# A change to a kernel

A Trainium2 kernel in Tile for eight cores. Each change is traced through the code before it is run; then its result is given, and at the end why.

## The inputs

From the reference program:

~~~python
kernel_name = 'mk_seq_preln_d2_jaxref_r8_ab8d63'
~~~

The reference program's inputs, by name, type and shape, before any split over the cores:

~~~text
L0_attn_x: bfloat16 [1, 1024, 256]
L0_attn_Wq: bfloat16 [256, 256]
L0_attn_Wk: bfloat16 [256, 256]
L0_attn_Wv: bfloat16 [256, 256]
L0_attn_Wo: bfloat16 [256, 256]
L0_ffn_w_gate_up: bfloat16 [2048, 256]
L0_ffn_w_down: bfloat16 [256, 1024]
L1_attn_wq: bfloat16 [256, 2048]
L1_attn_wk: bfloat16 [256, 512]
L1_attn_wv: bfloat16 [256, 512]
L1_attn_wo: bfloat16 [2048, 256]
L1_ffn_w_fc: bfloat16 [1024, 256]
L1_ffn_w_proj: bfloat16 [256, 1024]
~~~

## The kernel

This version passes the check below.

~~~python
from contextlib import ExitStack
import numpy as np
import ml_dtypes
from concourse import mybir
import concourse.bass as bass
ACT = mybir.ActivationFunctionType
ALU = mybir.AluOpType
AX = mybir.AxisListType
BF = mybir.dt.bfloat16
F32 = mybir.dt.float32
G = [list(range(8))]
ALL = ("core_a", "core_b", "hbm")
def input_shard_spec():
    return {
        "L0_attn_x": (None, ALL, None),
        "L0_ffn_w_gate_up": (ALL, None),
        "L0_ffn_w_down": (None, ALL),
        "L1_attn_wq": (None, ALL),
        "L1_attn_wk": (None, ALL),
        "L1_attn_wv": (None, ALL),
        "L1_ffn_w_fc": (ALL, None),
        "L1_ffn_w_proj": (None, ALL),
    }
def _bf(a):
    return np.ascontiguousarray(np.asarray(a, np.float32).astype(ml_dtypes.bfloat16))
def _tables():
    t = np.arange(1024, dtype=np.float32)
    fr = (np.float32(10000.0) ** (-np.arange(0, 64, 2, dtype=np.float32) / np.float32(64))).astype(np.float32)
    th = np.outer(fr, t).astype(np.float32)
    cos, sin = np.cos(th), np.sin(th)
    cosT = np.concatenate([cos] * 4, 0)
    sinT = np.concatenate([-sin, sin, -sin, sin], 0)
    kT = np.concatenate([cos, cos, -sin, sin], 0)
    return cosT, sinT, kT
def kernel(tc, ins, outs):
    nc = tc.nc
    out = outs[0]
    V, S, P, T, SP = nc.vector, nc.scalar, nc.gpsimd, nc.tensor, nc.sync
    E = mybir.EngineType
    cos_np, sin_np, ktab_np = _tables()
    tabs_d = nc.inline_tensor(_bf(np.stack([cos_np, sin_np, ktab_np], 1)), name="ropetab")
    consts_np = np.zeros((128, 384), np.float32)
    consts_np[:, 0:128] = np.eye(128)
    consts_np[:, 128:256] = np.triu(np.ones((128, 128)))
    pp = np.arange(128) % 64
    consts_np[:, 256:384] = pp[:, None] == pp[None, :]
    consts_d = nc.inline_tensor(_bf(consts_np), name="constsb")
    with tc.sbuf_pool(name="w", bufs=1) as wp, tc.sbuf_pool(name="rot", bufs=3) as rp, \
         tc.psum_pool(name="psS", bufs=2) as pS, tc.psum_pool(name="psB", bufs=2) as pB, \
         tc.psum_pool(name="psO", bufs=2) as pO, \
         tc.manual_schedule(engines={E.PE, E.Activation, E.DVE, E.Pool, E.SP}), ExitStack() as stack:
        def psS():
            return pS.tile([128, 1024], F32, name="s", tag="s")
        def psB(cols=512, dt=F32):
            return pB.tile([128, cols], dt, name="b", tag="b")
        def psO(cols=512, dt=F32):
            return pO.tile([128, cols], dt, name="o", tag="o")
        def sb(shape, nm, dt=BF):
            return wp.tile(shape, dt, name=nm)
        xs = sb([128, 256], "xs")
        cst = sb([128, 384], "cst")
        wgu, wdn = sb([128, 2, 256], "wgu"), sb([128, 2, 128], "wdn")
        wfc, wpj = sb([128, 256], "wfc"), sb([128, 2, 128], "wpj")
        wq0, wk0, wv0, wo0 = (sb([128, 2, 256], n) for n in ("wq0", "wk0", "wv0", "wo0"))
        wq1, wk1, wv1 = sb([128, 2, 256], "wq1"), sb([128, 2, 64], "wk1"), sb([128, 2, 64], "wv1")
        tabs, wo1 = sb([128, 3, 1024], "tabs"), sb([128, 16, 257], "wo1")
        r2 = lambda n: ins[n].rearrange("(t p) f -> p t f", p=128)
        ident, tri, sel = cst[:, 0:128], cst[:, 128:256], cst[:, 256:384]
        xall, w0a = sb([128, 8, 256], "xall"), sb([128, 8, 772], "w0a")
        xT, w1a = sb([128, 8, 2, 128], "xT"), sb([128, 8, 512], "w1a")
        oT, oa = sb([128, 8, 256], "oT"), sb([128, 8, 256], "oa")
        oka, okb = sb([128, 8, 2], "oka"), sb([128, 2], "okb")
        oT2, oa2 = sb([128, 8, 256], "oT2"), sb([128, 8, 256], "oa2")
        SP.dma_start(out=xs[:], in_=ins["L0_attn_x"][0])
        SP.dma_start(out=cst[:], in_=consts_d[:, :])
        SP.dma_start(out=wgu[:], in_=r2("L0_ffn_w_gate_up"))
        SP.dma_start(out=wdn[:], in_=r2("L0_ffn_w_down"))
        SP.dma_start(out=wfc[:], in_=ins["L1_ffn_w_fc"][:, :])
        SP.dma_start(out=wpj[:], in_=r2("L1_ffn_w_proj"))
        SP.dma_start(out=wk0[:], in_=r2("L0_attn_Wk"))
        SP.dma_start(out=wq0[:], in_=r2("L0_attn_Wq"))
        S.preload_act_table_set("natural_log_exp_and_others")
        e5, e6 = sb([128, 1], "e5", F32), sb([128, 1], "e6", F32)
        onesf = sb([128, 128], "onesf", F32)
        clc = sb([128, 2], "clc", F32)
        CL = float((128.0 - 1e-6) / 128.0)
        junk = sb([128, 512], "junk")
        vS = sb([128, 8, 65], "vS")
        V.memset(junk[:], 0.25)
        V.memset(e5[:], 1e-5)
        V.memset(e6[:], 1e-6)
        V.memset(onesf[:], 1.0)
        V.memset(clc[:, 0:1], CL)
        V.memset(clc[:, 1:2], -CL)
        def warm(n, mk=psS):
            d = mk()
            for _ in range(n):
                T.matmul(d[:, 0:512], lhsT=junk[:, 0:128], rhs=junk[:], start=True, stop=True)
        def stats(src, nm):
            st = sb([128, 6], "st" + nm, F32)
            mv = sb([128, 2], "mv" + nm, F32)
            V.bn_stats(st[:], src)
            V.bn_aggr(mv[:], st[:])
            return mv
        def rstd(var, eps, nm):
            rs = sb([128, 1], "rs" + nm, F32)
            S.activation(rs[:], var, ACT.Ln, bias=eps[:])
            S.activation(rs[:], rs[:], ACT.Exp, scale=-0.5)
            return rs
        def norm(src, nm, eps, want=False):
            mv = stats(src, nm)
            rs = rstd(mv[:, 1:2], eps, nm)
            y = sb([128, 256], "y" + nm)
            V.tensor_scalar(y[:], src, mv[:, 0:1], rs[:], ALU.subtract, ALU.mult)
            return (y, mv) if want else y
        def transp2(src, mk):
            pt = mk(256, BF)
            for i in range(2):
                T.transpose(pt[:, i * 128:(i + 1) * 128], src[:, i * 128:(i + 1) * 128], ident)
            return pt
        two = lambda ap: ap.rearrange("p (n f) -> p n f", n=2)
        warm(7)
        xn = norm(xs[:], "1", e5)
        w0m = sb([128, 772], "w0m")
        gs = sb([128, 2], "gs", F32)
        pw = psB(768, BF)
        for o in range(2):
            for k in range(2):
                T.transpose(pw[:, k * 256 + o * 128:k * 256 + o * 128 + 128], wgu[:, o, k * 128:(k + 1) * 128], ident)
        for k in range(2):
            T.transpose(pw[:, 512 + k * 128:640 + k * 128], wdn[:, k, :], ident)
        S.copy(w0m[:, 0:768], pw[:])
        V.tensor_reduce(gs[:, 0:1], wfc[:], axis=AX.X, op=ALU.add, apply_absolute_value=True)
        V.tensor_reduce(gs[:, 1:2], wpj[:], axis=AX.XY, op=ALU.add, apply_absolute_value=True)
        V.tensor_copy(w0m[:, 768:770], gs[:])
        V.tensor_tensor(w0m[:, 770:772], gs[:], w0m[:, 768:770], ALU.subtract)
        cc = stack.enter_context(tc.collective(replica_groups=G, shared_outs=[xall[:], w0a[:], xT[:], w1a[:], oT[:], oa[:], oka[:], oT2[:], oa2[:]], sems=9))
        sx, sw0, sxT, sw1, soT, soa, sok, soT2, soa2 = cc.sems
        def send(dst, src, sem, repeat):
            return cc.remote_dma_broadcast_einops(dst, src, remote_sem=sem, repeat=repeat)
        n1 = send(xall[:], xn[:], sx, "R p f -> S p R f")
        n2 = send(w0a[:], w0m[:], sw0, "R p f -> S p R f")
        P.memset(vS[:], 1.0)
        onesb, mh = sb([128, 128], "onesb"), sb([128, 1], "mh", F32)
        P.memset(onesb[:], 1.0)
        P.memset(mh[:], -0.5)
        P.memset(okb[:], 1.0)
        cc.wait_inc(sx, n1, acquire=[xall[:]])
        V.memset(wv0[:, 0, 0:1], 0.0)
        SP.dma_start(out=wv0[:], in_=r2("L0_attn_Wv"))
        SP.dma_start(out=wo0[:], in_=r2("L0_attn_Wo"))
        pt = transp2(xn[:], psO)
        xnT = sb([128, 2, 128], "xnT")
        S.copy(xnT[:], two(pt[:]))
        pw2 = psB(512, BF)
        for k in range(2):
            T.transpose(pw2[:, k * 128:(k + 1) * 128], wfc[:, k * 128:(k + 1) * 128], ident)
            T.transpose(pw2[:, 256 + k * 128:384 + k * 128], wpj[:, k, :], ident)
        wT1 = sb([128, 512], "wT1")
        S.copy(wT1[:], pw2[:])
        warm(6)
        Gh, Gl, Th, Tl = (sb([128, 2, 256], n) for n in ("Gh", "Gl", "Th", "Tl"))
        for m in range(2):
            g_ = psB(256)
            for r in range(8):
                T.matmul(g_[:], lhsT=xall[:, r, m * 128:(m + 1) * 128], rhs=xall[:, r, :], start=r == 0, stop=r == 7)
            S.copy(Gh[:, m, :], g_[:])
            V.tensor_tensor(Gl[:, m, :], g_[:], Gh[:, m, :], ALU.subtract)
        sc0 = float(1.0 / np.sqrt(8.0))
        warm(1)
        ts = [psO(256), psO(256)]
        n = 0
        for src in (Gh, Gl):
            for k in range(2):
                for m in range(2):
                    T.matmul(ts[m][:], lhsT=src[:, k, m * 128:(m + 1) * 128], rhs=wk0[:, k, :], start=n == 0, stop=n == 3)
                n += 1
        for m in range(2):
            S.activation(Th[:, m, :], ts[m][:], ACT.Copy, scale=-sc0)
            V.scalar_tensor_tensor(Tl[:, m, :], ts[m][:], -sc0, Th[:, m, :], ALU.mult, ALU.subtract)
        warm(1)
        ss = [psB(256), psB(256)]
        n = 0
        for src in (Th, Tl):
            for k in range(2):
                for m in range(2):
                    T.matmul(ss[m][:], lhsT=wq0[:, k, m * 128:(m + 1) * 128], rhs=src[:, k, :], start=n == 0, stop=n == 3)
                n += 1
        pv = psO(256)
        for f in range(2):
            for k in range(2):
                T.matmul(pv[:, f * 128:(f + 1) * 128], lhsT=wv0[:, k, f * 128:(f + 1) * 128], rhs=xnT[:, k, :], start=k == 0, stop=k == 1)
        vT = sb([128, 2, 128], "vT")
        A, wos, B = (sb([128, 2, 256], n) for n in ("A", "wos", "B"))
        mn, sm, rsm = (sb([128, 2], n, F32) for n in ("mn", "sm", "rsm"))
        for m in range(2):
            V.tensor_reduce(mn[:, m:m + 1], ss[m][:], axis=AX.X, op=ALU.min)
        for m in range(2):
            S.activation(A[:, m, :], ss[m][:], ACT.Exp, bias=mn[:, m:m + 1], scale=-1.0, accum_out=sm[:, m:m + 1])
        S.copy(vT[:], two(pv[:]))
        for m in range(2):
            V.reciprocal(rsm[:, m:m + 1], sm[:, m:m + 1])
            V.tensor_scalar(wos[:, m, :], wo0[:, m, :], rsm[:, m:m + 1], None, ALU.mult)
        warm(4)
        bs = [psB(256), psB(256)]
        for k in range(2):
            for m in range(2):
                T.matmul(bs[m][:], lhsT=A[:, k, m * 128:(m + 1) * 128], rhs=wos[:, k, :], start=k == 0, stop=k == 1)
        S.copy(B[:, 0, :], bs[0][:])
        V.tensor_copy(B[:, 1, :], bs[1][:])
        warm(1)
        p_ = psO(256)
        for k in range(2):
            T.matmul(p_[:], lhsT=vT[:, k, :], rhs=B[:, k, :], start=k == 0, stop=k == 1)
        x1 = sb([128, 256], "x1", F32)
        V.tensor_tensor(x1[:], p_[:], xs[:], ALU.add)
        SP.dma_start(out=wq1[:], in_=r2("L1_attn_wq"))
        SP.dma_start(out=wk1[:], in_=r2("L1_attn_wk"))
        SP.dma_start(out=wv1[:], in_=r2("L1_attn_wv"))
        SP.dma_start(out=tabs[:], in_=tabs_d[:, :, :])
        SP.dma_start(out=wo1[:, :, 0:256], in_=r2("L1_attn_wo"))
        cc.wait_inc(sw0, n2, acquire=[w0a[:]])
        gsum, gam, thr, nthr = (sb([128, 2], n, F32) for n in ("gsum", "gam", "thr", "nthr"))
        x1n = norm(x1[:], "2", e5)
        S.preload_act_table_set("silu_and_others")
        warm(8)
        pt = transp2(x1n[:], psO)
        x1T = sb([128, 2, 128], "x1T")
        V.tensor_copy(x1T[:], two(pt[:]))
        V.tensor_reduce(gsum[:], w0a[:, :, 768:772].rearrange("p r (h t) -> p t r h", h=2), axis=AX.XY, op=ALU.add)
        t3_ = [psS(), psS()]
        gb = [t[:, 0:256] for t in t3_] + [psB(256)[:], psO(256)[:]]
        ub = [t[:, 512:768] for t in t3_] + [psB(256)[:], psO(256)[:]]
        def gu(dst, t, j):
            for k in range(2):
                T.matmul(dst[:, j * 128:(j + 1) * 128], lhsT=w0a[:, t // 2, k * 256 + (t % 2) * 128:k * 256 + (t % 2) * 128 + 128],
                         rhs=x1T[:, k, :], start=k == 0, stop=k == 1)
        sg, h0 = sb([128, 1024], "sg"), sb([128, 1024], "h0")
        for hf in range(4):
            for j in range(2):
                gu(gb[hf], 2 * hf + j, j)
            for j in range(2):
                gu(ub[hf], 8 + 2 * hf + j, j)
            sl = slice(hf * 256, hf * 256 + 256)
            S.activation(sg[:, sl], gb[hf], ACT.Silu)
            V.tensor_tensor(h0[:, sl], ub[hf], sg[:, sl], ALU.mult)
        S.preload_act_table_set("natural_log_exp_and_others")
        pg = psB(2)
        T.matmul(pg[:], lhsT=onesf[:], rhs=gsum[:], start=True, stop=True)
        p_ = psS()[:, 0:256]
        for i in range(8):
            T.matmul(p_, lhsT=h0[:, i * 128:(i + 1) * 128], rhs=w0a[:, i, 512:768], start=i == 0, stop=i == 7)
        V.tensor_scalar(gam[:], pg[:], 1.0 / (1024 * 256), None, ALU.mult)
        V.tensor_scalar(thr[:], gam[:], 1e-6, 0.5, ALU.add, ALU.mult)
        gi2 = sb([128, 2], "gi2", F32)
        V.tensor_tensor(gi2[:], gam[:], gam[:], ALU.mult)
        V.reciprocal(gi2[:], gi2[:])
        V.tensor_scalar(nthr[:], thr[:], -1.0, None, ALU.mult)
        x2 = sb([128, 256], "x2", F32)
        V.tensor_tensor(x2[:], p_, x1[:], ALU.add)
        x2n, mv3 = norm(x2[:], "3", e5, True)
        warm(8)
        pt = transp2(x2n[:], psO)
        x2T = sb([128, 2, 128], "x2T")
        V.tensor_copy(x2T[:], two(pt[:]))
        warm(9)
        w1m, lt = sb([128, 512], "w1m"), sb([128, 512], "lt")
        for i in range(2):
            sl = slice(i * 256, i * 256 + 256)
            V.tensor_scalar(lt[:, sl], wT1[:, sl], nthr[:, i:i + 1], None, ALU.is_lt)
            V.scalar_tensor_tensor(w1m[:, sl], wT1[:, sl], thr[:, i:i + 1], lt[:, sl], ALU.is_gt, ALU.subtract)
        wqs = sb([128, 2, 4, 2, 32], "wqs")
        wqv = wq1[:].rearrange("p k (h a j) -> p k h a j", h=4, a=2)
        wkd = sb([128, 2, 2, 64], "wkd")
        for k in range(2):
            for a in range(2):
                P.tensor_copy(wqs[:, k, :, a, :], wqv[:, k, :, 1 - a, :])
        P.tensor_copy(wkd[:, :, 0], wk1[:])
        for a in range(2):
            P.tensor_copy(wkd[:, :, 1, a * 32:a * 32 + 32], wk1[:, :, (1 - a) * 32:(1 - a) * 32 + 32])
        f1, f2 = sb([128, 16, 128], "f1", F32), sb([128, 16, 64], "f2", F32)
        P.tensor_tensor(f1[:], wo1[:, :, 0:128], wo1[:, :, 128:256], ALU.add)
        P.tensor_tensor(f2[:], f1[:, :, 0:64], f1[:, :, 64:128], ALU.add)
        n3 = send(xT[:], x2T[:], sxT, "R p k f -> S p R k f")
        n4 = send(w1a[:], w1m[:], sw1, "R p f -> S p R f")
        cc.wait_inc(sxT, n3, acquire=[xT[:]])
        x2c = sb([128, 256], "x2c", F32)
        ws = sb([128, 16], "ws", F32)
        qT = sb([128, 4, 2, 256], "qT")
        kT = sb([128, 1024], "kT")
        aT = sb([128, 8, 2, 128], "aT")
        wq_f = [wq1[:].rearrange("p k (m f) -> p k m f", m=2), wqs[:].rearrange("p k (m h) a j -> p k m (h a j)", m=2)]
        def kmm(dst, c):
            for k in range(2):
                T.matmul(dst, lhsT=wkd[:, k].rearrange("p a f -> p (a f)"), rhs=xT[:, 2 * c:2 * c + 2, k, :], start=k == 0, stop=k == 1)
        t3 = {}
        def kmul(src, c):
            t3[c] = rp.tile([128, 256], BF, name="t3", tag="t3", bufs=4)
            V.tensor_tensor(t3[c][:], src, tabs[:, 2, c * 256:(c + 1) * 256], ALU.mult)
        def kfin(c, copy):
            kd = psB(256)
            T.matmul(kd[:], lhsT=sel, rhs=t3[c][:], start=True, stop=True)
            copy(kT[:, c * 256:(c + 1) * 256], kd[:])
        tq = {}
        def qmm(dst, c, v):
            for m in range(2):
                for k in range(2):
                    T.matmul(dst[:, m * 256:(m + 1) * 256], lhsT=wq_f[v][:, k, m, :], rhs=xT[:, 2 * c:2 * c + 2, k, :], start=k == 0, stop=k == 1)
        def qmul(src, c, v):
            tq[v] = rp.tile([128, 2, 256], BF, name=f"t{v}", tag=f"t{v}")
            V.tensor_tensor(tq[v][:], two(src), tabs[:, v, c * 256:(c + 1) * 256].unsqueeze(1).to_broadcast([128, 2, 256]), ALU.mult)
        qc, qw = {}, {}
        def qproj(c):
            q_ = psB()
            qmm(q_[:], c, 0)
            qc[c], qw[c] = (rp.tile([128, 2, 256], BF, name=n, tag=n) for n in ("qc", "qw"))
            V.tensor_copy(qc[c][:], two(q_[:]))
            for g in range(2):
                for a in range(2):
                    p0, p1 = 64 * g + 32 * a, 64 * g + 32 * (1 - a)
                    SP.dma_start(out=qw[c][p0:p0 + 32], in_=qc[c][p1:p1 + 32])
        def qrope(c, add):
            t = [rp.tile([128, 2, 256], BF, name=f"t{v}", tag=f"t{v}") for v in range(2)]
            for v, src in enumerate((qc[c], qw[c])):
                V.tensor_tensor(t[v][:], src[:], tabs[:, v, c * 256:(c + 1) * 256].unsqueeze(1).to_broadcast([128, 2, 256]), ALU.mult)
            add.tensor_tensor(qT[:, c], t[0][:], t[1][:], ALU.add)
        def vmm(v_):
            for r in range(8):
                for k in range(2):
                    T.matmul(v_[:, r * 64:(r + 1) * 64], lhsT=xT[:, r, k, :], rhs=wv1[:, k, :], start=k == 0, stop=k == 1)
        sc1 = 0.125
        both = (0, 1)
        steps = []
        for c in (3, 1, 0):
            steps += [(c, kt, both) for kt in range(2 * c + 1)] + [(c, 2 * c + 1, (1,))]
        steps += [(2, 4, both), (2, 5, (1,))] + [(2, kt, both) for kt in range(3)] + [(2, 3, (0,)), (2, 3, (1,))]
        left = {j: j + 1 for j in range(8)}
        o_t = {}
        def scores(n):
            c, kt, jjs = steps[n]
            sl = slice(128 * jjs[0], 128 * jjs[-1] + 128)
            sp = psS()
            s4 = sp[:].rearrange("p (g m f) -> p g m f", g=2, m=2)
            for g in range(2):
                T.matmul(s4[:, g, :, sl], lhsT=kT[64 * g:64 * g + 64, kt * 128:(kt + 1) * 128],
                         rhs=qT[64 * g:64 * g + 64, c, :, sl], start=True, stop=True)
            pt = rp.tile([128, 2, 2, 256], BF, name="pt", tag="pt", bufs=5)
            S.activation(pt[:, :, :, sl], s4[:, :, :, sl], ACT.Exp, scale=sc1)
            return pt
        def mask(n, pt):
            c, kt, jjs = steps[n]
            if kt >= 2 * c:
                q0 = 128 * (kt - 2 * c)
                dg = pt[:, :, :, q0:q0 + 128].rearrange("p g m f -> p (g m) f")
                V.tensor_tensor(dg, dg, tri.unsqueeze(1).to_broadcast([128, 4, 128]), ALU.mult)
        pend = []
        def flush():
            while pend:
                j, an = pend.pop(0)
                tp = psB(256, BF)
                for m in range(2):
                    T.transpose(tp[:, m * 128:(m + 1) * 128], an[:, 128 * m:128 * m + 128], ident)
                V.tensor_copy(aT[:, j], two(tp[:]))
        def pvmm(n, pt):
            c, kt, jjs = steps[n]
            for jj in reversed(jjs):
                j = 2 * c + jj
                first = left[j] == j + 1
                left[j] -= 1
                if first:
                    o_t[j] = psO(260)
                o3 = o_t[j][:].rearrange("p (h f) -> p h f", h=4)
                for g in range(2):
                    for m in range(2):
                        T.matmul(o3[:, 2 * m + g, :], lhsT=pt[:, g, m, jj * 128:jj * 128 + 128], rhs=vS[:, kt, :],
                                 start=first and g == 0 and m == 0, stop=left[j] == 0, skip_group_check=True)
                if left[j] == 0:
                    rec = rp.tile([128, 4], F32, name="rec", tag="rec")
                    V.reciprocal(rec[:], o3[:, :, 64])
                    an = rp.tile([128, 256], BF, name="an", tag="an")
                    V.tensor_tensor(an[:].rearrange("p (h f) -> p h f", h=4), o3[:, :, 0:64], rec[:].unsqueeze(2).to_broadcast([128, 4, 64]), ALU.mult)
                    pend.append((j, an))
        sqk, sqq = sb([128, 1024], "sqk"), sb([128, 4, 2, 256], "sqq")
        nmx, okv, okf = sb([128, 2], "nmx"), sb([1, 4], "okv", F32), sb([1, 1], "okf", mybir.dt.int32)
        def sq_k():
            P.tensor_tensor(sqk[:], kT[:], kT[:], ALU.mult)
        def sq_q(c):
            P.tensor_tensor(sqq[:, c], qT[:, c], qT[:, c], ALU.mult)
        def norms():
            pn = psB(16)
            for i in range(8):
                for m in range(2):
                    T.matmul(pn[:, i:i + 1], lhsT=sqq[:, i // 2, m, 128 * (i % 2):128 * (i % 2) + 128], rhs=onesb[:, 0:1], start=m == 0, stop=m == 1)
            for i in range(8):
                T.matmul(pn[:, 8 + i:9 + i], lhsT=sqk[:, 128 * i:128 * i + 128], rhs=onesb[:, 0:1], start=True, stop=True)
            V.tensor_reduce(nmx[:], pn[:].rearrange("p (a b) -> p a b", a=2), axis=AX.X, op=ALU.max)
        def bound():
            pb = psB(256, BF)
            for i in range(2):
                T.transpose(pb[0:1, 128 * i:128 * i + 128], nmx[:, i:i + 1], ident)
            V.tensor_reduce(okv[:, 0:2], pb[0:1].rearrange("p (a b) -> p a b", a=2), axis=AX.X, op=ALU.max)
            V.tensor_tensor(okv[:, 2:3], okv[:, 0:1], okv[:, 1:2], ALU.mult)
            V.tensor_scalar(okb[0:1, 0:1], okv[:, 2:3], float(2 * (8 * 60.0) ** 2), None, ALU.is_le)
        def safe_attention():
            ptr = psB(128, BF)
            T.transpose(ptr[:], tri, ident)
            negm = sb([128, 128], "negm", F32)
            V.tensor_scalar(negm[:], ptr[:], 1.0, 1e30, ALU.subtract, ALU.mult)
            fmx, fex, fpt = sb([128, 2], "fmx", F32), sb([128, 1024], "fex"), sb([128, 1024], "fpt")
            frc, fan = sb([128, 4], "frc", F32), sb([128, 256], "fan")
            S.preload_act_table_set("natural_log_exp_and_others")
            for j in range(8):
                w = 128 * (j + 1)
                o = psO(260)
                o3 = o[:].rearrange("p (h f) -> p h f", h=4)
                for h in range(4):
                    m, g = h // 2, h % 2
                    sp = psS()
                    for a in range(0, w, 512):
                        b = min(w, a + 512)
                        T.matmul(sp[:, a:b], lhsT=qT[64 * g:64 * g + 64, j // 2, m, 128 * (j % 2):128 * (j % 2) + 128],
                                 rhs=kT[64 * g:64 * g + 64, a:b], start=True, stop=True)
                    V.tensor_tensor(sp[:, w - 128:w], sp[:, w - 128:w], negm[:], ALU.add)
                    V.tensor_reduce(fmx[:, 0:1], sp[:, 0:w], axis=AX.X, op=ALU.max)
                    V.tensor_scalar(fmx[:, 1:2], fmx[:, 0:1], -sc1, None, ALU.mult)
                    S.activation(fex[:, 0:w], sp[:, 0:w], ACT.Exp, bias=fmx[:, 1:2], scale=sc1)
                    pb = psB(1024, BF)
                    for kt in range(j + 1):
                        T.transpose(pb[:, 128 * kt:128 * kt + 128], fex[:, 128 * kt:128 * kt + 128], ident)
                    V.tensor_copy(fpt[:, 0:w], pb[:, 0:w])
                    for kt in range(j + 1):
                        T.matmul(o3[:, h, :], lhsT=fpt[:, 128 * kt:128 * kt + 128], rhs=vS[:, kt, :],
                                 start=h == 0 and kt == 0, stop=h == 3 and kt == j, skip_group_check=True)
                V.reciprocal(frc[:], o3[:, :, 64])
                V.tensor_tensor(fan[:].rearrange("p (h f) -> p h f", h=4), o3[:, :, 0:64], frc[:].unsqueeze(2).to_broadcast([128, 4, 64]), ALU.mult)
                tp = psB(256, BF)
                for m in range(2):
                    T.transpose(tp[:, m * 128:(m + 1) * 128], fan[:, 128 * m:128 * m + 128], ident)
                V.tensor_copy(aT[:, j], two(tp[:]))
        k0, q3p, q3s = psB(256), psB(), psO()
        kmm(k0[:], 0)
        qmm(q3p[:], 3, 0)
        qmm(q3s[:], 3, 1)
        kmul(k0[:], 0)
        qmul(q3p[:], 3, 0)
        kfin(0, S.copy)
        qmul(q3s[:], 3, 1)
        V.tensor_tensor(qT[:, 3], tq[0][:], tq[1][:], ALU.add)
        k12, v_ = psO(), psO()
        kmm(k12[:, 0:256], 1)
        kmm(k12[:, 256:512], 2)
        pts = {0: scores(0)}
        kmul(k12[:, 0:256], 1)
        kmul(k12[:, 256:512], 2)
        pts[1] = scores(1)
        kfin(1, V.tensor_copy)
        vmm(v_)
        V.tensor_copy(vS[:, :, 0:64], v_[:].rearrange("p (r f) -> p r f", r=8))
        kfin(2, V.tensor_copy)
        def k3a():
            k3 = psB(256)
            kmm(k3[:], 3)
            kmul(k3[:], 3)
        side = {0: lambda: qproj(1), 1: k3a, 2: lambda: kfin(3, V.tensor_copy), 3: lambda: (qrope(1, V), qproj(0)),
                5: lambda: qproj(2), 6: lambda: qrope(0, P), 8: lambda: (qrope(2, P), sq_k(), [sq_q(c) for c in range(4)])}
        N = len(steps)
        for n in range(N):
            if n + 2 < N:
                pts[n + 2] = scores(n + 2)
            mask(n, pts[n])
            if n:
                pt = pts.pop(n - 1)
                old, pend[:] = list(pend), []
                pvmm(n - 1, pt)
                new, pend[:] = list(pend), old
            if n in side:
                side[n]()
            if n == 0:
                V.tensor_scalar(x2c[:], x2[:], mv3[:, 0:1], None, ALU.subtract)
            else:
                flush()
                pend[:] = new
        pvmm(N - 1, pts[N - 1])
        warm(2)
        flush()
        warm(1)
        V.tensor_reduce(ws[:], f2[:], axis=AX.X, op=ALU.add)
        V.tensor_scalar(wo1[:, :, 256], ws[:], 1.0 / 256, None, ALU.mult)
        rsW = sb([128, 256], "rsW", F32)
        def tail(oT_, oa_, soT_, soa_, again):
            S.preload_act_table_set("gelu_and_others")
            if not again:
                cc.wait_inc(sw1, n4, acquire=[w1a[:]])
            n5 = cc.remote_dma_broadcast_einops(oT_[:], aT[:].rearrange("p s m f -> p s (m f)"), remote_sem=soT_, rearrange="R p S f -> S p R f")
            cc.wait_inc(soT_, n5, acquire=[oT_[:]])
            if not again:
                norms()
                pr = psB(256)
                for i in range(8):
                    T.matmul(pr[:], lhsT=onesb[:], rhs=w1a[:, i, 256:512], start=i == 0, stop=i == 7)
                V.tensor_copy(rsW[:], pr[:])
                warm(3)
            p_ = psO(257)
            for t in range(16):
                T.matmul(p_[:], lhsT=oT_[:, t // 2, (t % 2) * 128:(t % 2) * 128 + 128], rhs=wo1[:, t, :], start=t == 0, stop=t == 15)
            pm = sb([128, 1], "pm", F32)
            y4, z4 = sb([128, 256], "y4"), sb([128, 256], "z4")
            g4, cp4, sl4 = sb([128, 1], "g4", F32), sb([128, 2], "cp4", F32), sb([128, 1], "sl4", F32)
            V.tensor_copy(pm[:], p_[:, 256:257])
            V.scalar_tensor_tensor(y4[:], p_[:, 0:256], pm[:], x2c[:], ALU.subtract, ALU.add)
            V.tensor_reduce(g4[:], y4[:], axis=AX.X, op=ALU.max, apply_absolute_value=True)
            V.tensor_scalar(cp4[:], clc[:], g4[:], None, ALU.mult)
            V.tensor_scalar(z4[:], y4[:], cp4[:, 0:1], cp4[:, 1:2], ALU.min, ALU.max)
            mv4 = stats(y4[:], "4")
            x3 = sb([128, 256], "x3", F32)
            ve4 = sb([128, 1], "ve4", F32)
            V.tensor_scalar(ve4[:], mv4[:, 1:2], 1e-6, gi2[:, 0:1], ALU.add, ALU.mult)
            V.tensor_tensor(x3[:], p_[:, 0:256], x2[:], ALU.add)
            P.tensor_tensor(sl4[:], ve4[:], mh[:], ALU.pow)
            if not again:
                bound()
                n7 = send(oka[:], okb[:], sok, "R p f -> S p R f")
                cc.wait_inc(sok, n7, acquire=[oka[:]])
            warm(5)
            pt = transp2(z4[:], psB)
            z4T = sb([128, 2, 128], "z4T")
            S.copy(z4T[:], two(pt[:]))
            ph = [psO(), psB()]
            for n in range(2):
                for k in range(2):
                    T.matmul(ph[n][:], lhsT=z4T[:, k, :], rhs=w1a[:, 4 * n:4 * n + 4, k * 128:(k + 1) * 128], start=k == 0, stop=k == 1)
            hg, z5, d5, q5 = sb([128, 1024], "hg"), sb([128, 1024], "z5"), sb([128, 512], "d5"), sb([128, 1024], "q5")
            su, sq = sb([128, 2], "su", F32), sb([128, 2], "sq", F32)
            mx, sgn, g5, hl = sb([128, 4], "mx", F32), sb([128, 4], "sgn", F32), sb([128, 1], "g5", F32), sb([128, 2], "hl", F32)
            mean = sb([128, 1], "mean", F32)
            V.memset(sgn[:, 0:2], -1.0)
            V.memset(sgn[:, 2:4], 1.0)
            h512 = [slice(0, 512), slice(512, 1024)]
            for n in range(2):
                S.activation(hg[:, h512[n]], ph[n][:], ACT.Gelu, scale=sl4[:], accum_out=su[:, n:n + 1])
            for n in range(2):
                S.activation(q5[:, h512[n]], hg[:, h512[n]], ACT.Square, accum_out=sq[:, n:n + 1])
            V.tensor_scalar(d5[:], hg[:, 0:512], 1.0, -3e38, ALU.mult, ALU.max, accum_out=mx[:, 0:1])
            V.tensor_scalar(d5[:], hg[:, 0:512], -1.0, -3e38, ALU.mult, ALU.max, accum_out=mx[:, 2:3])
            V.tensor_scalar(d5[:], hg[:, 512:1024], 1.0, -3e38, ALU.mult, ALU.max, accum_out=mx[:, 1:2])
            V.tensor_scalar(mean[:], su[:, 0:1], su[:, 1:2], 1.0 / 1024, ALU.add, ALU.mult)
            V.tensor_scalar(d5[:], hg[:, 512:1024], -1.0, -3e38, ALU.mult, ALU.max, accum_out=mx[:, 3:4])
            V.scalar_tensor_tensor(mx[:], sgn[:], mean[:], mx[:], ALU.mult, ALU.add)
            V.tensor_reduce(g5[:], mx[:], axis=AX.X, op=ALU.max)
            V.tensor_scalar(hl[:], clc[:], g5[:], mean[:], ALU.mult, ALU.add)
            if not again:
                V.tensor_reduce(okf[:], oka[0:1, :, 0], axis=AX.X, op=ALU.min)
            for n in range(4):
                sl = slice(256 * n, 256 * n + 256)
                V.tensor_scalar(z5[:, sl], hg[:, sl], hl[:, 0:1], hl[:, 1:2], ALU.min, ALU.max)
            va, m2 = sb([128, 1], "va", F32), sb([128, 1], "m2", F32)
            sl5, mn5 = sb([128, 1], "sl5", F32), sb([128, 1], "mn5", F32)
            P.tensor_tensor(m2[:], mean[:], mean[:], ALU.mult)
            P.tensor_scalar(va[:], sq[:, 0:1], sq[:, 1:2], 1.0 / 1024, ALU.add, ALU.mult)
            P.tensor_tensor(va[:], va[:], m2[:], ALU.subtract)
            P.tensor_scalar(va[:], va[:], 1e-6, gi2[:, 1:2], ALU.add, ALU.mult)
            P.tensor_tensor(sl5[:], va[:], mh[:], ALU.pow)
            P.tensor_scalar(mn5[:], mean[:], sl5[:], -1.0, ALU.mult, ALU.mult)
            z5T = sb([128, 8, 128], "z5T")
            warm(9)
            x3b = sb([128, 256], "x3b", F32)
            mk = [psO, psB, psO, psB]
            ce = [S.copy, S.copy, V.tensor_copy, S.copy]
            p_ = psS()[:, 0:256]
            def proj(i0, i1):
                for i in range(i0, i1):
                    T.matmul(p_, lhsT=z5T[:, i, :], rhs=w1a[:, i, 256:512], start=i == 0, stop=i == 7)
            for n in range(4):
                pt = transp2(z5[:, 256 * n:256 * n + 256], mk[n])
                ce[n](z5T[:, 2 * n:2 * n + 2, :], two(pt[:]))
                if n == 2:
                    proj(0, 2)
            V.scalar_tensor_tensor(x3b[:], rsW[:], mn5[:], x3[:], ALU.mult, ALU.add)
            proj(2, 8)
            ob = sb([128, 256], "ob")
            V.scalar_tensor_tensor(ob[:], p_, sl5[:], x3b[:], ALU.mult, ALU.add)
            n6 = send(oa_[:], ob[:], soa_, "R p f -> S p R f")
            cc.wait_inc(soa_, n6, acquire=[oa_[:]])
            SP.dma_start(out=out[0].rearrange("(r p) f -> p r f", r=8), in_=oa_[:])
        tail(oT, oa, soT, soa, False)
        bounded = nc.values_load(okf[0:1, 0:1], engines=[E.PE, E.Activation, E.DVE, E.Pool, E.SP], min_val=0, max_val=1)
        with tc.If(bounded < 1, preferred_fallthrough_block=False):
            safe_attention()
            tail(oT2, oa2, soT2, soa2, True)
~~~

## The check

Each version is built for the chip and then run in the instruction-level simulator with its race detector on. The run must end, and the outputs must be finite and agree with the reference within bounds. A version can fail by a data race, a semaphore race, a deadlock, NaN or inf, wrong values, a read of memory that it has not written, or a refusal by the build. The simulator fills memory that was never written with NaN and refuses most reads of bytes that still belong to an earlier tile. Tile gives a tile its slot at its first write; tiles of one tag take their slots in the order in which the code first writes them, while other ready work may be reordered; a deadlock over slots is found when the kernel is built.

## Change 1, to the kernel above

~~~diff
--- before.py
+++ after.py
@@ -310,15 +310,13 @@
             tq[v] = rp.tile([128, 2, 256], BF, name=f"t{v}", tag=f"t{v}")
             V.tensor_tensor(tq[v][:], two(src), tabs[:, v, c * 256:(c + 1) * 256].unsqueeze(1).to_broadcast([128, 2, 256]), ALU.mult)
         qc, qw = {}, {}
-        def qproj(c):
-            q_ = psB()
-            qmm(q_[:], c, 0)
+        def qproj(c, q_, copy):
+            qmm(q_, c, 0)
             qc[c], qw[c] = (rp.tile([128, 2, 256], BF, name=n, tag=n) for n in ("qc", "qw"))
-            V.tensor_copy(qc[c][:], two(q_[:]))
-            for g in range(2):
-                for a in range(2):
-                    p0, p1 = 64 * g + 32 * a, 64 * g + 32 * (1 - a)
-                    SP.dma_start(out=qw[c][p0:p0 + 32], in_=qc[c][p1:p1 + 32])
+            copy(qc[c][:], two(q_))
+            for a in range(2):
+                SP.dma_start(out=qw[c][:].rearrange("(g a j) m f -> a g j (m f)", g=2, a=2)[a],
+                             in_=qc[c][:].rearrange("(g a j) m f -> a g j (m f)", g=2, a=2)[1 - a])
         def qrope(c, add):
             t = [rp.tile([128, 2, 256], BF, name=f"t{v}", tag=f"t{v}") for v in range(2)]
             for v, src in enumerate((qc[c], qw[c])):
@@ -443,7 +441,10 @@
         qmm(q3s[:], 3, 1)
         kmul(k0[:], 0)
         qmul(q3p[:], 3, 0)
+        q01 = psS()
+        qproj(1, q01[:, 0:512], S.copy)
         kfin(0, S.copy)
+        qproj(0, q01[:, 512:1024], S.copy)
         qmul(q3s[:], 3, 1)
         V.tensor_tensor(qT[:, 3], tq[0][:], tq[1][:], ALU.add)
         k12, v_ = psO(), psO()
@@ -461,8 +462,8 @@
             k3 = psB(256)
             kmm(k3[:], 3)
             kmul(k3[:], 3)
-        side = {0: lambda: qproj(1), 1: k3a, 2: lambda: kfin(3, V.tensor_copy), 3: lambda: (qrope(1, V), qproj(0)),
-                5: lambda: qproj(2), 6: lambda: qrope(0, P), 8: lambda: (qrope(2, P), sq_k(), [sq_q(c) for c in range(4)])}
+        side = {0: k3a, 1: lambda: kfin(3, V.tensor_copy), 2: lambda: (qproj(2, psB()[:], V.tensor_copy), qrope(1, P)),
+                4: lambda: qrope(0, P), 7: lambda: (qrope(2, P), sq_k(), [sq_q(c) for c in range(4)])}
         N = len(steps)
         for n in range(N):
             if n + 2 < N:
~~~

### Trace

1. The hunks, in order.
   - Hunk 1: `qproj(c)` becomes `qproj(c, q_, copy)`. The PSUM destination and the copy engine are now arguments. Four `SP.dma_start` calls per `c`, each on 32 partitions, become two. Each uses `rearrange("(g a j) m f -> a g j (m f)", g=2, a=2)` on `qw[c]` and `qc[c]`, tags "qw" and "qc".
   - Hunk 2: `q01 = psS()` (tag "s", 1024 F32, two banks). `qproj(1, q01[:, 0:512], S.copy)` comes before `kfin(0, S.copy)`, and `qproj(0, q01[:, 512:1024], S.copy)` after it.
   - Hunk 3: the `side` table moves. `k3a` goes 1 to 0, `kfin(3)` 2 to 1, `qproj(2)` 5 to 2 and `qrope(1)` 3 to 2 with its add on Pool. `qrope(0)` goes 6 to 4, and `qrope(2)` with the squares 8 to 7.

2. Arguments and shapes. `qmm(q_, c, 0)` writes `dst[:, m * 256:(m + 1) * 256]` for m=0,1, so 512 F32 = 2048 bytes, one bank. `q01[:, 0:512]` is the first bank of the slot and `q01[:, 512:1024]` the second. `two(q_)` makes [128,2,256], matching `qc[c]`. In the side table, `psB()[:]` is 512 F32, again one bank. The two groups m=0 and m=1 follow each other, k=0 with start and k=1 with stop. The second group's start clears bits over the bank but not data, and nothing accumulates on m=0 afterwards. These operands agree.

3. ScalarE copy. `copy(qc[c][:], two(q_))` with `S.copy` reads F32 PSUM and writes bf16 SBUF. The Trainium skill (ScalarE: Activation LUTs) lists copy as a filler in every table set, so the active set does not matter. Legal.

4. Tag "s" slots, two of them. Could `q01` close a cycle? Before it come the `p_` of the x2 product and the gate tiles, whose readers are earlier V and S work, and `warm` tiles, which nothing reads. `q01` takes one slot, `scores(0)` the other, and `scores(1)` needs `q01` released.
   - Release needs S to copy both halves.
   - PE order: kmm, qmm(3,0), qmm(3,1), qmm(1), the sel matmul of `kfin(0)`, qmm(0), k12, scores(0), scores(1).
   - S order: copy qc1, copy of kfin(0), copy qc0, Exp of scores(0).
   Every S item depends on PE work placed before scores(1). No cycle.

5. Tags "b" and "o". `k0` and `q3p` fill "b". The `kd` of `kfin(0)` waits for `kmul(k0)`, which precedes it on V. The `kd` of `kfin(1)` waits for `qmul(q3p)`, also earlier. "o" holds q3s, then k12 and v_. v_ waits on `qmul(q3s[:], 3, 1)`, issued before any V reader of k12. In the loop, n=0 gives k3, n=1 gives kd, n=2 gives the qproj(2) tile, each read by V in the same step. Flush tiles come one at a time. No cycle.

6. Tag depth in `rp`, bufs=3. "qc" and "qw" get c=1, 0, 2: three tiles for three slots. "t0"/"t1" get the tiles of c=3, then 1, 0, 2. The fourth waits for the qT[:,3] add, long done. Closed by the counts.

7. Does each qT slice exist before its scores? `steps` has c=3 at 0..7, c=1 at 8..11, c=0 at 12..13 and c=2 from 14. `scores(n + 2)` runs at the head of step n.
   - scores(8) at n=6: qrope(1) at n=2.
   - scores(12) at n=10: qrope(0) at n=4.
   - scores(14) at n=12: qrope(2) at n=7.
   For kT: scores(2) at n=0 needs kfin(1), which is in the prologue. scores(4) at n=2 needs kfin(2), in the prologue. scores(6) at n=4 needs kfin(3), now at n=1. `sq_k` and `sq_q` at n=7 come after all of them. The Pool add of qrope(1) has both inputs and output in SBUF, so no PSUM rule is met.

8. SP queue. The DMAs of qw1, qw0 and qw2 wait on S and V copies that are ahead of every consumer. The weight loads already sit in front. No new cross-wait.

9. The DMA view. `qw[c]` has 512 bf16 per partition, 1024 bytes. The view `"(g a j) m f -> a g j (m f)"` has steps a: 32 rows, g: 64 rows, j: 1 row, and (m f): 1 element, count 512. Indexing `[a]` leaves [[64 rows, 2], [1 row, 32], [1, 512]]. For a=0 the destination starts at partition 0 and the source, `[1 - a]`, at partition 32. As a flat reading, j=0, g=0 moves 32 to 0; j=31, g=1 moves 127 to 95. a=1 moves 0 to 32 and 64 to 96. That is exactly the permutation of the four removed DMAs, so the intent is right.

10. Does the machine walk it that way? Dim 0 is now g with count 2, and j, a non-leading dim, steps whole partitions on both sides. The Trainium skill (DMA: Bandwidth & Descriptors) says such an SBUF-side pattern builds and runs but mis-addresses: the DGE takes the partition from dim 0 only and applies later steps inside that partition's row. Its exemption is for a destination walked through a shape register, and nothing here uses one.
    - With a=0, the source touches partitions 32 and 96 only. j=0 reads the right 1024 bytes, j=1 reads bytes 1024..2047 past the tile base in the same partition, and j=31 reads 31744..32767.
    - The destination likewise writes 32 KiB in partitions 0 and 64, over whatever follows `qw[1]`.
    - Partitions 1..31 and 65..95 of qw[1] get nothing.

11. What do those reads meet on the first trip, c=1? The "qc" tag reserves three 1024-byte slots and only qc[1] is written. Unwritten slots of `rp` tags are thus likely inside the 32 KiB span, though placement is not printed. Apart from placement, `qrope(1, P)` reads `qw[c]` as `src[:]` over all 128 partitions at n=2. Partition 1 of qw[1] has had no write before it. Under this addressing, the V multiply by `tabs[:, 1, ...]` reads never-written bytes, if the DMA's own source did not do so first.

12. The doubt is whether the check's simulator follows the chip's dim-0 rule or flat indexing. Under flat indexing, step 9 gives a correct kernel, and steps 2 to 8 found nothing else. The printed lines do not decide this. The old code's four separate 32-partition DMAs satisfied the rule; the two new ones do not.

13. Weighing. Slots, banks, ordering and schedule all close. The only fault is the two-level partition walk in the `qw` DMAs. If the dim-0 rule holds, it is met on every schedule at the first qproj(1) DMA. It would show as a read past the tile into memory not written, or of unwritten qw rows, ahead of wrong values downstream or a race on overwritten neighbours. A pass remains quite possible if the simulator indexes flat. The forecast is a read of unwritten or out-of-tile memory, with moderate confidence.

Verdict before the run: it reads memory that it has not written, or goes out of bounds (chance of passing: 42 in 100).

### Result

The version read memory that it had not written, or went out of bounds.

~~~text
concourse.bass_interp.WorkerFailure: Worker process crashed during simulation: 1 (exit code 1), 2 (exit code 1), 3 (exit code 1), 4 (exit code 1), 5 (exit code 1), 6 (exit code 1), 7 (exit code 1), 8 (exit code 1)
Worker 1 raised ValueError: qc_507: access pattern [[32768, 2], [1, 16384]] at element offset 16384, with 2-byte elements, spans bytes [0, 32768) of each partition, counted from the tensor's first byte there, but the tensor's bytes there are [0, 1024). On trn2 a run past the end does not wrap into the next partition: it lands on whatever is allocated after the tensor in the same one. Keep the access inside the tensor, or allocate one tensor that covers the whole range
(The other workers' errors are in this exception's `raised`, and on stderr.)
~~~

## Trying a fix

Step 10 found it: in the message, 32768 is g's 64 rows of 512 elements, 16384 is 32 rows folded into one run, and offset 16384 is partition 32 of qc_507, the a=0 source. Each DMA must take one contiguous partition range, so g needs separate DMAs.

~~~diff
--- before.py
+++ after.py
@@ -315,7 +315,8 @@
             qc[c], qw[c] = (rp.tile([128, 2, 256], BF, name=n, tag=n) for n in ("qc", "qw"))
             copy(qc[c][:], two(q_))
-            for a in range(2):
-                SP.dma_start(out=qw[c][:].rearrange("(g a j) m f -> a g j (m f)", g=2, a=2)[a],
-                             in_=qc[c][:].rearrange("(g a j) m f -> a g j (m f)", g=2, a=2)[1 - a])
+            for g in range(2):
+                for a in range(2):
+                    p0, p1 = 64 * g + 32 * a, 64 * g + 32 * (1 - a)
+                    SP.dma_start(out=qw[c][p0:p0 + 32], in_=qc[c][p1:p1 + 32])
         def qrope(c, add):
             t = [rp.tile([128, 2, 256], BF, name=f"t{v}", tag=f"t{v}") for v in range(2)]
~~~

Each DMA now steps partitions only in its leading dimension, reads 1024 bytes per partition inside qc, and the four cover all 128 partitions of qw once. Three qc and three qw tiles fit three slots. The early q01 projection, S.copy and moved side entries stay; tags s and b appear to close without a cycle. The remaining risk is a fault in that schedule which the first stop hid. Chance of passing: 92 in 100.

The patched version passed the check.

The run confirms that four DMAs per `qproj` call remove the refusal, and that `q01`, the `S.copy` calls and the moved `side` entries pass together; no hunk was tested alone, and a chip was not used. The patch cures the fault but gives up the merged pair of DMAs. "Each DMA must take one contiguous partition range" is too strong: only dim 0 may step across partitions. No other printed DMA view splits SBUF partitions.

## Why change 1 failed

The rule is the Trainium skill's (DMA: Bandwidth & Descriptors): the DGE takes an SBUF operand's partition from dim 0 only, and applies later steps inside that partition's row.

Before the change, each of the four DMAs used `qw[c][p0:p0 + 32]` and `qc[c][p1:p1 + 32]`. Their dim 0 steps one row, and everything else stays inside it.

The fault is one that a chip would meet too: the skill reports data landing in unrelated SBUF bytes, measured on trn2. This kernel was not run on a chip.

The trace in hindsight. Step 10 decided it, after step 9 had derived the pattern. Steps 9 and 10 hold. Step 12's doubt is settled: the simulator refuses the access instead of indexing flat across partitions. Step 11's read of unwritten `qw` rows was never reached, because the source bound stopped the run first, and its "likely" about slot placement was a guess that the result did not need.

The patched version keeps `q01`, the moved table and the `rp` tiles of tags "qc" and "qw". Its pass therefore agrees with steps 2 to 8, the slot count of step 6 included.

To carry over. When several SBUF DMAs over partition blocks are merged by a `rearrange` that splits dim 0, write out the resulting steps and check that only dim 0 moves across partitions; any later step of a whole row runs along the same partition past the tile.
